# A change to a kernel

A Trainium2 kernel in Tile. Each change is traced through the code before it is run; then its result is given, and at the end why.

## The inputs

The reference program's inputs, by name, type and shape:

~~~text
x: float32 [3125, 64]
src: int32 [100000]
dst: int32 [100000]
edge_attr_128: float32 [100000, 128]
edge_attr_64: float32 [100000, 64]
edge_type_32: int32 [100000]
L0_gnn_relation_weight: float32 [32, 64, 64]
L0_gnn_res_w1: float32 [64, 64]
L0_gnn_res_w2: float32 [64, 64]
L2_gnn_W_f: float32 [256, 64]
L2_gnn_b_f: float32 [64]
L2_gnn_W_s: float32 [256, 64]
L2_gnn_b_s: float32 [64]
L3_gnn_W1l: float32 [64, 320]
L3_gnn_b1l: float32 [320]
L3_gnn_W1r: float32 [64, 320]
L3_gnn_b1r: float32 [320]
L3_gnn_att1: float32 [5, 64]
L3_gnn_bias1: float32 [64]
L3_gnn_W2l: float32 [64, 320]
L3_gnn_b2l: float32 [320]
L3_gnn_W2r: float32 [64, 320]
L3_gnn_b2r: float32 [320]
L3_gnn_att2: float32 [5, 64]
L3_gnn_bias2: float32 [64]
L3_gnn_Wfc: float32 [64, 64]
L3_gnn_bfc: float32 [64]
~~~

## The kernel

This version passes the check below. Parts that the changes do not touch are left out, as marked.

~~~python
from contextlib import ExitStack
from types import SimpleNamespace
import numpy as np
import concourse.bass as bass
import concourse.tile as tile
from concourse import mybir
from concourse.bass import ds
from concourse._compat import with_exitstack
F32 = mybir.dt.float32
I32 = mybir.dt.int32
I16 = mybir.dt.int16
U8 = mybir.dt.uint8
BF = mybir.dt.bfloat16
# ... lines 14 to 16 left out
ET = mybir.EngineType
PSUM = bass.MemoryType.PSUM
DRAM = bass.MemoryType.DRAM
P = 128
D = 64
R = 32
H = 5
T = 4
# ... lines 25 to 29 left out
W = 25
# ... lines 31 to 37 left out
def any_order(ctx: ExitStack, tc: tile.TileContext, a: dict, out: bass.AP):
    nc = tc.nc
    N = out.shape[0]
    NP = a["x"].shape[0]
    NB = NP // P
    NC = a["src"].shape[1]
# ... lines 44 to 76 left out
    with tc.tile_pool(name="prep", bufs=1) as prep, tc.tile_pool(name="prep_ps", bufs=1, space=PSUM) as pps:
# ... lines 78 to 87 left out
        HC = NC // 2
# ... lines 89 to 92 left out
        ends = prep.tile([HC, 2, 2], F32)
        nc.vector.tensor_reduce(ends[:, 0, :], rows, AX.X, OP.min)
        nc.vector.tensor_reduce(ends[:, 1, :], rows, AX.X, OP.max)
        eps_ = pps.tile([P, 2, NC], F32)
        for s in range(2):
            for h in range(2):
                nc.tensor.transpose(eps_[:, s, h * HC:(h + 1) * HC], ends[:, s, h:h + 1].to_broadcast([HC, P]),
# ... lines 100 to 103 left out
        nc.vector.tensor_scalar(lo, pcol, float(P), None, op0=OP.mult)
        hi = prep.tile([P, 1], F32)
        nc.vector.tensor_scalar(hi, lo, float(P), None, op0=OP.add)
# ... lines 107 to 141 left out
        step = prep.tile([P, NB], F32)
# ... lines 143 to 163 left out
    n_items = nc.values_load(total, min_val=1, max_val=NB * NC,
                             skip_runtime_bounds_check_because="every edge ends in a block")
# ... lines 166 to 181 left out
    def ends_of(work, c, b):
# ... lines 183 to 185 left out
        m = work.tile([P, T, P], F32, tag="ends")
# ... lines 187 to 189 left out
    def ends_t_of(work, psum, m, mask):
        pt = psum.tile([P, T, P], F32, tag="pt")
        for t in range(T):
            nc.tensor.transpose(pt[:, t, :], m[:, t, :], ident)
        mt = work.tile([P, T, P], F32, tag="ends_t")
        nc.scalar.activation(mt, pt, AF.Copy)
# ... lines 196 to 198 left out
        nc.scalar.activation(neg, pt, AF.Identity, bias=neg_col, scale=-NEG)
# ... lines 200 to 259 left out
    with tc.tile_pool(name="a0", bufs=1) as a0:
# ... lines 261 to 299 left out
        with tc.tile_pool(name="n0", bufs=1) as work, tc.tile_pool(name="n0w", bufs=3) as roll, \
# ... lines 301 to 312 left out
            for b in range(NB):
                pt = psum.tile([P, P], F32)
                nc.tensor.transpose(pt, hs[:, b].rearrange("p s d -> p (s d)"), ident)
                ht = roll.tile([P, P], F32)
                nc.scalar.activation(ht, pt, AF.Copy)
# ... lines 318 to 421 left out
    with tc.tile_pool(name="a3", bufs=1) as a3:
# ... lines 423 to 463 left out
            with tc.tile_pool(name="w3", bufs=2) as work, tc.tile_pool(name="p3", bufs=1, space=PSUM) as psum:
# ... lines 465 to 512 left out
        with tc.tile_pool(name="n4", bufs=1) as work, tc.tile_pool(name="np4", bufs=2, space=PSUM) as psum:
# ... lines 514 to 521 left out
            full = N // P
            nc.sync.dma_start(out[:full * P].rearrange("(b p) d -> p b d", p=P), x[:, :full, :])
            if N % P:
                nc.sync.dma_start(out[full * P:], x[:N % P, full, :])
def done_after(n, e, b):
    nch = -(-e // (2 * EC)) * 2
    return nch if b * P >= n else min(nch, -(-b * P * e // (n * EC)) + 2)
class Background:
    def __init__(self, lanes=1, rest=0):
        self.tasks, self.lanes, self.rest = [], lanes, rest
    def add(self, *tasks):
        self.tasks += [[task, 0] for task in tasks]
    def add_next(self, *tasks):
        self.tasks[self.lanes:self.lanes] = [[task, 0] for task in tasks]
    def step(self, n=1):
        for _ in range(n):
            for entry in self.tasks[:self.lanes]:
                if entry[1]:
                    entry[1] -= 1
                    continue
                got = next(entry[0], self)
                if got is self:
                    self.tasks.remove(entry)
                elif got:
                    entry[1] = self.rest
class Streams:
    def __init__(self, *streams):
        self.streams = streams
    def step(self, n=1):
        for _ in range(n):
            for stream in self.streams:
                stream.step()
    def finish(self):
        while any(stream.tasks for stream in self.streams):
# ... lines 556 to 569 left out
    nc.vector.tensor_scalar(t.bitcast(I32), v.bitcast(I32), 1, None, op0=OP.arith_shift_right)
# ... lines 571 to 580 left out
def some_blocks(nb, most=6):
    runs, b = [], 0
    while b < nb:
        n = max(1, min(most, (nb - b) // 2))
        runs.append((b, b + n))
        b += n
    return runs
@with_exitstack
def in_order(ctx: ExitStack, tc: tile.TileContext, a: dict, out: bass.AP, s0, stop=None):
    nc = tc.nc
    N = out.shape[0]
    NP = a["x"].shape[0]
    NB = NP // P
    NC = a["src"].shape[1]
    NG = NC // G
    E = s0.E
# ... lines 597 to 599 left out
    RUNS = some_blocks(NB)
# ... lines 601 to 609 left out
    def window_regs(engines, g):
        _, regs = nc.values_load_multi_w_load_instructions(
            s0.win[0:1, g * G:(g + 1) * G], engines=engines, min_val=0, max_val=N - 1,
            skip_runtime_bounds_check_because="every edge ends in a node")
        return regs
    def gather(out_, table, index, c, t):
        if c * EC + t * P < E:
# ... lines 617 to 645 left out
    def finish(v):
        full = N // P
        nc.sync.dma_start(out[:full * P].rearrange("(b p) d -> p b d", p=P), v[:, :full, :])
        if N % P:
            nc.sync.dma_start(out[full * P:], v[:N % P, full, :])
# ... lines 651 to 661 left out
    with tc.tile_pool(name="w0", bufs=2) as work, tc.tile_pool(name="b0", bufs=1) as bgp, \
# ... lines 663 to 665 left out
        bg = Background()
# ... lines 667 to 736 left out
        def sums(p):
            j = p % 2 * 2
            nc.vector.tensor_reduce(grp[p // 2]["att"][:, :, j:j + 2].rearrange("p t j -> p j t"), st[p]["th"], AX.X, OP.add)
        def count_edges(p, jj):
            c = 2 * p + jj
            lo1, hi1 = st[p]["cnt"][jj]
            if c % G == 0:
                grp[p // 2]["ends"] = window_regs([ET.DVE, ET.Activation], p // 2)
            end = grp[p // 2]["ends"][c % G]
# ... lines 746 to 756 left out
        def spread(g):
            rep = work.tile([P, T, G, 32], F32, bufs=1)
            nc.scalar.activation(rep, grp[g]["att"][:, :, :, None].to_broadcast([P, T, G, 32]), AF.Copy)
            grp[g]["rep"] = rep
# ... lines 761 to 774 left out
        def softmax(g):
            s = grp[g]
            res = s["res"]
            pt = work.tile([P, T, P], F32, bufs=1)
            nc.vector.tensor_tensor_reduce(pt.rearrange("p t e -> p (t e)"), s["pl"].rearrange("p t e -> p (t e)"),
                                           s["neg"], 1.0, high, OP.add, OP.min, res[:, D:D + 1])
            nc.scalar.activation(pt, pt, AF.Exp, bias=res[:, D:D + 1], scale=-1.0, accum_out=res[:, D + 1:D + 2])
            s["pt"] = pt
        def turn_back(g):
            pb = psum.tile([P, T, P], F32)
            for t in range(T):
                nc.tensor.transpose(pb[:, t, :], grp[g]["pt"][:, t, :], ident)
            pw = work.tile([P, T, P], F32, bufs=1)
            nc.scalar.activation(pw, pb, AF.Copy)
            grp[g]["pw"] = pw
        def gather_up(g):
            s = grp[g]
            po = psum.tile([P, D], F32, tag="pl")
            for j in range(G):
                gf = s["gs"][j].bitcast(F32)
                for t in range(T):
                    nc.tensor.matmul(po[j * 32:(j + 1) * 32, :], s["pw"][:, t, j * 32:(j + 1) * 32], gf[:, t, 96:],
                                     start=(t == 0), stop=(t == T - 1))
            s["po"] = po
        def put(g):
            s = grp.pop(g)
            nc.vector.tensor_copy(s["res"][:, :D], s["po"])
            ends = window_regs([ET.SP], g)
            for j in range(G):
                nc.sync.dma_start(sums0[j % 2][ds(ends[j], W), :D + 3], s["res"][j * 32:j * 32 + W, :D + 3])
        def finish0(b0, b1):
# ... lines 806 to 840 left out
            for b in range(b0, b1):
                pt = psum.tile([P, P], F32, tag="bg")
                nc.tensor.transpose(pt, hs[:, b - b0].rearrange("p s d -> p (s d)"), ident)
                yield 1
                ht = bgp.tile([P, P], F32)
                nc.scalar.activation(ht, pt, AF.Copy)
                yield 1
                pr = psum.tile([P, 2, D], F32, tag="bg")
# ... lines 849 to 876 left out
        runs = list(RUNS)
        for i in range(NPR + 2):
# ... lines 879 to 881 left out
            if i % 2 == 0 and g >= 0:
                spread(g)
# ... lines 884 to 890 left out
            if i % 2 and g >= 0:
                gather_up(g)
# ... lines 893 to 902 left out
            if i < NPR:
# ... lines 904 to 909 left out
                sums(i)
                st.pop(i)
            bg.step()
            if i % 2 == 0 and g >= 0:
                turn_back(g)
            if i % 2 and g >= 0:
                put(g)
                while runs and (g + 1) * G >= done_after(N, E, runs[0][1]):
                    bg.add(finish0(*runs.pop(0)))
# ... lines 919 to 945 left out
    def stack_steps(psum, vp, i, vt, bufs=1):
        pt = psum.tile([P, 2, P], BF, name="pvt", tag="bg", bufs=bufs)
        for s in range(2):
            nc.tensor.transpose(pt[:, s, :], vp[:, i, 2 * s:2 * s + 2, :].rearrange("p s d -> p (s d)"), ident_b)
        yield 1
        nc.scalar.activation(vt, pt, AF.Copy)
# ... lines 952 to 964 left out
    HC = H * K2
    GW = D + 3 * HC // 2
    HN = H * W
# ... lines 968 to 972 left out
    with tc.tile_pool(name="a1", bufs=1) as a1, tc.tile_pool(name="w1", bufs=3) as work, \
            tc.tile_pool(name="b1", bufs=1) as bgp, tc.tile_pool(name="p1", bufs=1, space=PSUM) as psum, \
# ... lines 975 to 980 left out
        bg = Background(2)
# ... lines 982 to 1051 left out
        def after(k, all_of_it=False):
            if k >= 0:
                behind.append(after_steps(k))
            while behind:
# ... lines 1056 to 1060 left out
        runs = list(RUNS)
        bg.add(weights2())
        for k in range(-5, 4 * NB + 1):
# ... lines 1064 to 1071 left out
            if k > 3 * NB and k - 3 * NB == runs[0][1]:
                bg.add(norm2(*runs.pop(0)))
# ... lines 1074 to 1081 left out
    for layer in (1, 2):
        gat.append(SimpleNamespace(
            table=dram.tile([NP, GW], I32, name=f"table3_{layer}"),
            win=dram.tile([NP * 3, HC // 2], I32, name=f"win3_{layer}"),
            sums=sums3[layer - 1],
# ... lines 1087 to 1154 left out
    with tc.tile_pool(name="w2", bufs=2) as work, tc.tile_pool(name="b2", bufs=1) as bgp, \
# ... lines 1156 to 1165 left out
        ends, starts = Background(), Background()
        bg = Streams(ends, starts)
        for layer in (1, 2):
            starts.add(weights3(bgp, layer))
        def group(g):
            relr = work.tile([P, G * EC], I16)
            nc.sync.dma_start(relr, s0.rel_d[g * G:(g + 1) * G].rearrange("(o j) k -> o (j k)", o=1).to_broadcast([P, G * EC]))
            grp[g] = dict(relr=relr, ends=window_regs([ET.SP], g))
# ... lines 1174 to 1181 left out
        def load(c):
# ... lines 1183 to 1191 left out
            nc.sync.dma_start(xw[:75], win2[ds(grp[g]["ends"][c % G] * 3, 75)])
# ... lines 1193 to 1221 left out
        def gather_up(c):
            g = grp[c // G]
            j = c % G
            if j == 0:
                po = psum.tile([P, D], F32)
                g["po"] = po
            for t in range(T):
                nc.tensor.matmul(g["po"][j * 32:(j + 1) * 32, :], g["m"][:, j, t, :], st[c]["gate"][:, t, :],
                                 start=(t == 0), stop=(t == T - 1))
            st.pop(c)
        def put(g):
            s = grp.pop(g)
            res = work.tile([P, D], F32)
            nc.vector.tensor_copy(res, s["po"])
            for j in range(G):
                nc.sync.dma_start(sums2[j % 2][ds(s["ends"][j], W)], res[j * 32:j * 32 + W])
        def finish2(b0, b1):
            n = b1 - b0
            v = bgp.tile([P, 2, 6, D], F32, name="v")[:, :, :n]
            xb = x[:, b0:b1, :]
            yield from [None] * 12
            for i in range(2):
                nc.sync.dma_start(v[:, i], rows_of(sums2[i], b0, b1))
            yield from [None] * 12
            nc.vector.tensor_tensor(v[:, 0], v[:, 0], v[:, 1], op=OP.add)
            yield
            nc.vector.tensor_tensor(v[:, 0], v[:, 0], xb, op=OP.add)
            yield
            nc.vector.scalar_tensor_tensor(xb, v[:, 0], 0.0, xb, op0=OP.max, op1=OP.add)
            yield
            yield from norm_steps(bgp, x, b0, b1, x)
            if stop != "L2":
                starts.add(pre3(bgp, psum, 1, x, b0, b1))
        AHEAD = 4
        runs = list(RUNS)
        for i in range(-AHEAD, NC + 4):
            at = lambda off: 0 <= i + off < NC
            if at(AHEAD):
                load(i + AHEAD)
            bg.step()
            if at(1):
                if (i + 1) % G == 0:
                    matrices((i + 1) // G)
                product_of(i + 1)
            bg.step()
            if at(-3):
                gather_up(i - 3)
            bg.step()
            if at(0):
                logarithms(i)
            bg.step(2)
            if at(-1):
                gates(i - 1)
            bg.step()
            if at(-2):
                messages(i - 2)
            bg.step()
            if at(-3) and (i - 3) % G == G - 1:
                put((i - 3) // G)
                while runs and i - 2 >= done_after(N, E, runs[0][1]):
                    ends.add(finish2(*runs.pop(0)))
        bg.finish()
    if stop == "L2":
        finish(x)
        return
    K = D + 1
    fcw = weight_tiles(late, D, "fcw")
    def weights_fc(room):
        w2 = loads(room, "fc_w", [P, D], a["fc_w2"])
        b3 = loads(room, "fc_b", [3, D], a["fc_b3"])
        yield from [None] * 8
        yield from weight_steps(room, w2, b3, fcw, D)
    def attend(layer):
        s3 = gat[layer - 1]
        v = x if layer == 1 else hid
        with tc.tile_pool(name="w3", bufs=2) as work, tc.tile_pool(name="b3", bufs=1) as bgp, \
                tc.tile_pool(name="p3", bufs=1, space=PSUM) as psum, tc.manual_schedule():
            wins3 = [work.tile([P, HC // 2], I32, name=f"win{i}", bufs=1) for i in range(5)]
            for xw in wins3:
                nc.vector.memset(xw, 0)
            fifth_far = bgp.tile([P, 1], F32)
            nc.vector.tensor_scalar(fifth_far, fifth, -MASK, None, op0=OP.mult)
            wo = bgp.tile([P, 3, D], F32)
            for i in range(3):
                n = min(P, H * K - i * P)
                nc.sync.dma_start(wo[:n, i, :], a[f"gat_wo{layer}"][i * P:i * P + n])
# ... lines 1308 to 1314 stand in the diff
            def group(g):
                relr = work.tile([P, G * EC], I16)
                nc.sync.dma_start(relr, s0.rel_d[g * G:(g + 1) * G].rearrange("(o j) k -> o (j k)", o=1).to_broadcast([P, G * EC]))
                m3 = work.tile([P, G * EC], BF)
                neg = work.tile([P, G * EC], BF)
                grp[g] = dict(ends=window_regs([ET.SP], g), m3=m3, neg=neg, relr=relr)
            def ends_of(g):
                nc.vector.tensor_scalar(grp[g]["m3"], grp[g]["relr"], third, None, op0=OP.is_equal)
            def others(c):
                s, j = grp[c // G], slice(c % G * EC, (c % G + 1) * EC)
                nc.scalar.activation(s["neg"][:, j], s["relr"][:, j], AF.Abs, scale=MASK, bias=fifth_far)
# ... lines 1326 to 1332 stand in the diff
                nc.sync.dma_start(xw[:75], s3.win[ds(grp[c // G]["ends"][c % G] * 3, 75)])
                st[c] = dict(gx=gx, xw=xw)
            def z(c, half):
                s = st[c]
                pz = psum.tile([P, 2, 512], F32, bufs=2)
                s["pz", half] = pz
                gxb, xwb, j = s["gx"].bitcast(BF), s["xw"].bitcast(BF), c % G
                for tt in range(2):
                    t = half * 2 + tt
                    for k in range(3):
                        nc.tensor.matmul(pz[:, tt, :HC], ident_b, gxb[:, t, 2 * D + k * HC:2 * D + (k + 1) * HC],
                                         start=(k == 0), stop=False)
                    nc.tensor.matmul(pz[:, tt, :HC], grp[c // G]["m3"][:, j * EC + t * P:j * EC + (t + 1) * P], xwb,
# ... lines 1346 to 1352 stand in the diff
            def sums(c, half):
                s = st[c]
                if half == 0:
                    al = work.tile([P, T, H], F32, bufs=3)
                    s["al"] = al
                nc.vector.tensor_reduce(s["al"][:, half * 2:half * 2 + 2, :],
                                        s["zt", half].rearrange("p t (h d) -> p t h d", h=H), AX.X, OP.add)
            def spread(c):
                rep = work.tile([P, T, W, H], F32)
                nc.scalar.activation(rep, st[c]["al"][:, :, None, :].to_broadcast([P, T, W, H]), AF.Copy)
                st[c]["rep"] = rep
            def turn(c):
                pl = psum.tile([HN, T, P], F32)
                for t in range(T):
                    nc.tensor.transpose(pl[:, t, :], st[c]["rep"][:, t].rearrange("p n h -> p (n h)"), ident)
                st[c]["pl"] = pl
# ... lines 1369 to 1375 stand in the diff
                nc.scalar.activation(pt, pt, AF.Exp, bias=res[:, D:D + 1], scale=-1.0, accum_out=res[:, D + 1:D + 2])
                s["res"], s["pt"] = res, pt
            def turn_back(c):
                pb = psum.tile([P, T, HN], F32, name="pb", tag="back")
                for t in range(T):
                    nc.tensor.transpose(pb[:, t, :], st[c]["pt"][:, t, :], ident[:HN, :HN])
                pw = work.tile([P, T, HN], F32)
                nc.scalar.activation(pw, pb, AF.Copy)
                st[c]["pw"] = pw
            def gather_up(c):
                s = st[c]
                po = psum.tile([HN, D], F32, name="po", tag="back")
                gxf = s["gx"].bitcast(F32)
                for t in range(T):
                    nc.tensor.matmul(po, s["pw"][:, t, :], gxf[:, t, :D], start=(t == 0), stop=(t == T - 1))
                s["po"] = po
            def put(c):
                s = st.pop(c)
                nc.scalar.activation(s["res"][:, :D], s["po"], AF.Copy)
                nc.sync.dma_start(s3.sums[c % 2][ds(grp[c // G]["ends"][c % G] * H, HN), :D + 2], s["res"][:, :D + 2])
            def finish3(b0, b1):
                n = b1 - b0
                q = bgp.tile([P, 2, RUN3, H, SW], F32, name="sums")[:, :, :n]
                w = bgp.tile([P, 3, RUN3, H], F32, name="wq")[:, :, :n]
                t = bgp.tile([P, 3, RUN3, H], F32, name="tq")[:, :, :n]
                ag = bgp.tile([P, RUN3, H, K], F32, name="ag")[:, :n]
                yield from [None] * 14
                for i in range(2):
                    nc.sync.dma_start(q[:, i], s3.sums[i][b0 * P * H:b1 * P * H].rearrange("(b p h) d -> p b h d", p=P, h=H))
                yield from [None] * 28
                top = s3.top[:, b0:b1, :]
                big, den, inv = (t[:, i] for i in range(3))
                nc.vector.tensor_tensor(big, q[:, 0, :, :, D], q[:, 1, :, :, D], op=OP.min)
                yield
                nc.vector.tensor_tensor(big, big, top, op=OP.min)
                yield
                nc.vector.tensor_tensor(w[:, 2], big, top, op=OP.subtract)
                for i in range(2):
                    nc.vector.tensor_tensor(w[:, i], big, q[:, i, :, :, D], op=OP.subtract)
                yield 1
                nc.scalar.activation(w, w, AF.Exp)
                yield 1
                for i in range(2):
                    nc.vector.tensor_tensor(t[:, i], w[:, i], q[:, i, :, :, D + 1], op=OP.mult)
                yield
                nc.vector.tensor_tensor(den, t[:, 0], t[:, 1], op=OP.add)
                yield
                nc.vector.tensor_tensor(den, den, w[:, 2], op=OP.add)
                yield
                nc.vector.tensor_scalar(inv, den, 1e-16, None, op0=OP.add)
                yield
                nc.vector.reciprocal(inv, inv)
                yield
                nc.vector.tensor_scalar(inv, inv, 1.0 / H, None, op0=OP.mult)
                yield
                nc.vector.tensor_tensor(ag[:, :, :, D], den, inv, op=OP.mult)
                nc.vector.tensor_tensor(w, w, inv[:, None].to_broadcast([P, 3, n, H]), op=OP.mult)
                yield
                for i in range(n):
                    agi = ag[:, i, :, :D]
                    for h in range(H):
                        nc.scalar.activation(ag[:, i, h, :D], v[:, b0 + i, :], AF.Copy, scale=w[:, 2, i, h:h + 1])
                        yield
                        for k in range(2):
# ... lines 1440 to 1445 stand in the diff
                    flat = ag[:, i].rearrange("p h k -> p (h k)")
                    at = bgp.tile([P, 3, P], F32, name="at")
                    pt = psum.tile([P, 3, P], F32, name="pt", tag="ends")
                    for k in range(3):
                        m = min(P, H * K - k * P)
                        nc.tensor.transpose(pt[:m, k, :], flat[:, k * P:k * P + m], ident)
                    yield 1
                    nc.scalar.activation(at[:, :2], pt[:, :2], AF.Copy)
                    nc.scalar.activation(at[:H * K - 2 * P, 2], pt[:H * K - 2 * P, 2], AF.Copy)
                    yield 1
                    po = psum.tile([P, D], F32, name="po3", tag="ends")
                    for k in range(3):
                        m = min(P, H * K - k * P)
                        nc.tensor.matmul(po, at[:m, k, :], wo[:m, k, :], start=(k == 0), stop=(k == 2))
                    yield 1
                    o = bgp.tile([P, D], F32, name="o")
                    nc.vector.tensor_tensor(o, po, bias, op=OP.add)
                    yield
                    nc.vector.tensor_scalar(hid[:, b0 + i, :], o, 0.0, None, op0=OP.max)
                    yield
                if stop == f"G{layer}":
                    return
                if layer == 1:
                    starts.add(pre3(bgp, psum, 2, hid, b0, b1))
                else:
                    starts.add(last(b0, b1))
            def last(b0, b1):
                n = b1 - b0
                vp = bgp.tile([P, RUN3, 4, D], BF, name="vp")
                r1 = bgp.tile([P, RUN3, D], F32, name="vr1")
                yield from part_steps(vp[:, :n], hid[:, b0:b1, :], r1[:, :n])
                for i in range(n):
                    vt = bgp.tile([P, 2, P], BF, name="vt")
                    yield from stack_steps(psum, vp, i, vt)
                    pf = psum.tile([P, D], F32, name="pf", tag="bg", bufs=1)
                    product(pf, vt, fcw)
                    yield 1
                    nc.vector.tensor_tensor(x[:, b0 + i, :], x[:, b0 + i, :], pf, op=OP.add)
                    yield
                yield from norm_steps(bgp, x, b0, b1, x)
                full = min(b1, N // P)
                if full > b0:
                    nc.sync.dma_start(rows_of(out, b0, full), x[:, b0:full, :])
                if b1 > full:
# ... lines 1490 to 1511 stand in the diff
                if at(0):
                    sums(i, 0)
                    others(i)
                bg.step(2)
# ... lines 1516 to 1537 stand in the diff
    for layer in (1, 2):
        attend(layer)
        if stop == f"G{layer}":
            finish(hid)
            return
@with_exitstack
def gnn_stack_kernel(ctx: ExitStack, tc: tile.TileContext, a: dict, out: bass.AP, edges, stop=None):
    nc = tc.nc
    N = out.shape[0]
    NP = a["x"].shape[0]
    NB = NP // P
    NC = a["src"].shape[1]
    HC = NC // 2
    const = ctx.enter_context(tc.tile_pool(name="lists", bufs=1))
    dram = ctx.enter_context(tc.tile_pool(name="lists_d", bufs=1, space=DRAM))
    s = SimpleNamespace(E=edges)
    s.rel_d = dram.tile([NC, EC], I16, name="rel_d")
    s.key_d = dram.tile([NC, EC], I16, name="key_d")
    win_d = dram.tile([NC, 1 + T], I32)
    first_d = dram.tile([NC], F32)
    s.table0 = dram.tile([NP * R, RW], I32, name="table0")
    s.sums0 = [dram.tile([NP, SW], F32, name=f"sums0_{i}") for i in range(2)]
    bad_i = const.tile([1, 1], I32)
    pcol_i = const.tile([P, 1], I32)
    nc.gpsimd.iota(pcol_i, pattern=[[0, 1]], base=0, channel_multiplier=1)
    s.iota_i = const.tile([P, P], I16, name="iota_i")
    nc.gpsimd.iota(s.iota_i, pattern=[[1, P]], base=0, channel_multiplier=0)
    s.pcols = const.tile([P, 3], F32, name="pcols")
    nc.vector.tensor_copy(s.pcols[:, 0:1], pcol_i)
    nc.vector.tensor_scalar(s.pcols[:, 1:2], pcol_i, float(P), None, op0=OP.add)
    p32_i = const.tile([P, 1], I32)
    nc.vector.tensor_scalar(p32_i, pcol_i, 31, None, op0=OP.bitwise_and)
    nc.vector.tensor_copy(s.pcols[:, 2:3], p32_i)
    s.ident = const.tile([P, P], F32, name="ident")
    nc.vector.tensor_scalar(s.ident, s.iota_i, s.pcols[:, 0:1], None, op0=OP.is_equal)
    s.ident_b = const.tile([P, P], BF, name="ident_b")
    nc.vector.tensor_scalar(s.ident_b, s.iota_i, s.pcols[:, 0:1], None, op0=OP.is_equal)
    s.minus_b = const.tile([P, P], BF, name="minus_b")
    nc.vector.tensor_scalar(s.minus_b, s.ident, -1.0, None, op0=OP.mult)
    s.iota_b = const.tile([P, P], BF, name="iota_b")
    nc.vector.tensor_copy(s.iota_b, s.iota_i)
    s.iota_w = const.tile([P, W * NB], I16, name="iota_w")
    nc.gpsimd.iota(s.iota_w, pattern=[[1, W * NB]], base=0, channel_multiplier=0)
    s.high = const.tile([P, 1], F32, name="high")
    nc.vector.memset(s.high, HIGH)
    s.x = const.tile([P, NB, D], F32, name="x")
    s.src = const.tile([P, NC, T], I32, name="src")
    s.rel = const.tile([P, NC, T], BF, name="rel")
    s.six = const.tile([P, NC, T], I32, name="six")
    s.lo_key = const.tile([P, NC, T], BF, name="lo_key")
    s.hi_key = const.tile([P, NC, T], F32, name="hi_key")
    s.win = const.tile([1, NC], I32, name="win")
    s.wins = const.tile([1, NC, T], I32, name="wins")
    with ExitStack() as es:
        one = es.enter_context(tc.tile_pool(name="t0", bufs=1))
        psum = es.enter_context(tc.tile_pool(name="t0p", bufs=2, space=PSUM))
        def stacked(src_ap, cols, name, step):
            parts = [one.tile([P, cols], BF, name=f"{name}{i}") for i in range(3)]
            with tc.tile_pool(name=name, bufs=2) as room:
                for c0 in range(0, cols, step):
                    cs = slice(c0, c0 + step)
                    v = room.tile([P, step], F32)
                    nc.sync.dma_start(v, src_ap[:, cs])
                    r1 = room.tile([P, step], F32)
                    split(nc, *(q[:, cs] for q in parts), v, r1)
            return parts
        wh, wm, wlo = stacked(a["rel_w2"], R * D, "wr", 1024)
        w3 = one.tile([P, R * D], BF)
        nc.vector.tensor_copy(w3[:D, :], wh[:D, :])
        nc.vector.tensor_copy(w3[D:, :], wlo[D:, :])
        nc.scalar.dma_start(s.x, a["x"].rearrange("(b p) d -> p b d", p=P))
        xh, xm, xl = stacked(a["xT2"], NP, "xt", 640)
        nc.vector.tensor_copy(xl[D:, :], xh[D:, :])
        nc.vector.tensor_copy(xh[D:, :], xm[D:, :])
        rows = es.enter_context(tc.tile_pool(name="t0w", bufs=2))
        for b in range(NB):
            row = rows.tile([P, R, RW], I32)
            row_b = row.bitcast(BF)
            nc.vector.tensor_copy(row.bitcast(F32)[:, :, 96:], s.x[:, b, None, :].to_broadcast([P, R, D]))
            ps = psum.tile([P, R, D], F32)
# ... lines 1618 to 1627 left out
        prep = es.enter_context(tc.tile_pool(name="order", bufs=1))
# ... lines 1629 to 1717 left out
def lay_out(inputs):
# ... lines 1719 to 1752 left out
    for b in range(1, npad // P):
        least[done_after(n, e, b)] = b * P
# ... lines 1755 to 1791 left out
~~~

## The check

Each version is built for the chip and then run in the instruction-level simulator with its race detector on. The run must end, and the outputs must be finite and agree with the reference within bounds. A version can fail by a data race, a semaphore race, a deadlock, NaN or inf, wrong values, a read of memory that it has not written, or a refusal by the build. The simulator fills memory that was never written with NaN and refuses most reads of bytes that still belong to an earlier tile. Tile gives a tile its slot at its first write; tiles of one tag take their slots in the order in which the code first writes them, while other ready work may be reordered; a deadlock over slots is found when the kernel is built. The race detector takes semaphore waits and drains, with what follows from them, as order. Queue order serves between TensorE's matmuls and transposes, except in the row-tile case below; on another engine it does not order a compute instruction's write after an earlier compute instruction's read, whatever the distance. It also counts as data races, when nothing orders them, two engines on one PSUM bank and 32-partition quadrant, reads included; two matmuls from different row tiles of one tiling mode into one bank and quadrant; and two Pool instructions in which different Q7 cores both read or both write the same 16 partitions, the cores being counted from each operand's start partition. A wait on an engine's compute instruction covers its earlier compute instructions. Most reads of SBUF or PSUM bytes last written under another tensor's name are refused, padding included.

## Change 1, to the kernel above

~~~diff
--- before.py
+++ after.py
@@ -1308,7 +1308,7 @@
             bias = bgp.tile([P, D], F32)
             nc.sync.dma_start(bias, a[f"gat_bias{layer}"].to_broadcast([P, D]))
             st, grp = {}, {}
-            ends, starts = Background(rest=2), Background(rest=2)
+            ends, starts = Background(rest=3), Background(rest=3)
             bg = Streams(ends, starts)
             if layer == 1:
                 starts.add(weights_fc(bgp))
@@ -1326,7 +1326,7 @@
             def load(c):
                 if c % G == 0:
                     group(c // G)
-                gx = work.tile([P, T, GW], I32, bufs=7)
+                gx = work.tile([P, T, GW], I32, bufs=8)
                 for t in range(T):
                     gather(gx[:, t, :], s3.table, src, c, t)
                 xw = wins3[c % len(wins3)]
@@ -1346,7 +1346,7 @@
                                      start=False, stop=True)
             def logits(c, half):
                 s = st[c]
-                zt = work.tile([P, 2, HC], F32)
+                zt = work.tile([P, 2, HC], F32, bufs=3)
                 nc.vector.scalar_tensor_tensor(zt, s["pz", half][:, :, :HC], 0.0, s3.att8[:, None, :].to_broadcast([P, 2, HC]),
                                                op0=OP.max, op1=OP.mult)
                 s["zt", half] = zt
@@ -1369,7 +1369,7 @@
             def softmax(c):
                 s, j = st[c], c % G
                 res = work.tile([HN, SW], F32, bufs=6)
-                pt = work.tile([HN, T, P], F32)
+                pt = work.tile([HN, T, P], F32, bufs=3)
                 nc.vector.tensor_tensor_reduce(pt.rearrange("p t e -> p (t e)"), s["pl"].rearrange("p t e -> p (t e)"),
                                                grp[c // G]["neg"][:HN, j * EC:(j + 1) * EC], 1.0, high[:HN], OP.add, OP.min,
                                                res[:, D:D + 1])
@@ -1440,6 +1440,7 @@
                             nc.scalar.activation(q[:, k, i, h, :D], q[:, k, i, h, :D], AF.Copy, scale=w[:, k, i, h:h + 1])
                             yield
                     yield 1
+                    yield 1
                     for k in range(2):
                         nc.vector.tensor_tensor(agi, agi, q[:, k, i, :, :D], op=OP.add)
                         yield k
@@ -1490,22 +1491,27 @@
                     nc.sync.dma_start(out[full * P:], x[:N - full * P, full, :])
             AHEAD = 3
             runs = some_blocks(NB, RUN3)
-            for i in range(-AHEAD, NC + 3):
+            for i in range(-AHEAD, NC + 4):
                 at = lambda off: 0 <= i + off < NC
                 if at(AHEAD):
                     load(i + AHEAD)
                 if at(0):
                     logits(i, 0)
+                if at(-1):
+                    sums(i - 1, 1)
+                    spread(i - 1)
                 bg.step()
                 if at(0):
                     z(i, 1)
                 bg.step(2)
-                if at(-3):
-                    gather_up(i - 3)
+                if at(-4):
+                    gather_up(i - 4)
                 bg.step()
                 if at(2) and (i + 2) % G == 0:
                     ends_of((i + 2) // G)
                 bg.step()
+                if at(-3):
+                    turn_back(i - 3)
                 if at(-2):
                     softmax(i - 2)
                 bg.step()
@@ -1516,22 +1522,16 @@
                 if at(1):
                     z(i + 1, 0)
                 bg.step()
-                if at(-3):
-                    put(i - 3)
+                if at(-4):
+                    put(i - 4)
                 bg.step()
                 if at(-1):
                     turn(i - 1)
                 bg.step()
                 if at(0):
                     logits(i, 1)
-                bg.step(2)
-                if at(-2):
-                    turn_back(i - 2)
-                bg.step()
-                if at(0):
-                    sums(i, 1)
-                    spread(i)
-                while runs and i - 2 >= done_after(N, E, runs[0][1]):
+                bg.step(3)
+                while runs and i - 3 >= done_after(N, E, runs[0][1]):
                     ends.add(finish3(*runs.pop(0)))
             bg.finish()
     RUN3 = 3
~~~

### Trace

1. The diff, in order.
- `Background(rest=3)` twice: spacing of background generators, no buffer.
- `gx` in `load`: 7 to 8 SBUF slots.
- `zt` in `logits`: 2 to 3 slots. `pt` in `softmax`: 2 to 3 slots.
- `finish3`: one more `yield 1`, before the adds of `q` into `agi`.
- Main loop: the end goes from `NC + 3` to `NC + 4`. `sums(.,1)` and `spread` move to the next trip, after `logits(i, 0)` (tiles `al`, `zt`, `rep`). `gather_up` and `put` go from offset -3 to -4 (`po`, tag `back`, and `res`, `gx`, `pw`). `turn_back` goes from -2 late in the trip to -3 before `softmax(i - 2)` (`pb`, tag `back`, and `pw`). `finish3` starts on `i - 3`.

2. Does `gx` have enough slots? `load(i + 3)` opens trip i, and the oldest chunk still unread is i-4, read by `gather_up(i - 4)` later in the trip. At i=4 the live chunks are 0 to 7, eight tiles in eight slots. At i=5 the load of chunk 8 takes the slot of chunk 0, whose last reader ran in trip 4. Eight slots suffice exactly.

3. The windows: `wins3[c % len(wins3)]` has five tiles. At trip 4 the load of chunk 7 overwrites tile 2, last read by `z(2, 1)` in trip 2. Neither reader moved. The one-off memset covers partitions past 75. This closes.

4. `zt` and `al`. Trip 4 writes zt(4,0), then `sums(3, 1)` reads zt(3,1), `sums(4, 0)` reads zt(4,0), and `logits(4, 1)` writes zt(4,1). At most two are live, in three slots. `al(3)` is created by `sums(3, 0)` in trip 3, completed by `sums(3, 1)` in trip 4, and read at once by `spread(3)`. `al(4)` comes later in trip 4, so three slots are ample. `rep(3)` is written before `turn(3)` in the same trip.

5. `pz` has two slots of two banks. The order is z(4,0) in trip 3, then logits(3,1), logits(4,0), z(4,1), z(5,0), logits(4,1). z(4,1) takes the slot released by logits(3,1), and z(5,0) the one released by logits(4,0). Each reader precedes the new writer in code.

6. `pl` has one slot. In trip 4 `softmax(2)` reads pl(2), and only then `turn(3)` writes pl(3). This also closes. The exponential tile `pt`: `turn_back(1)` reads pt(1), then `softmax(2)` writes pt(2); three slots are plenty.

7. `pw` has the pool's two slots. In trip 4 `gather_up(0)` reads pw(0), written by `turn_back(0)` in trip 3, then `turn_back(1)` writes pw(1). `res` has six: in trip 4 res(0), res(1) and res(2) are live, and `put(0)` ends res(0).

8. Tag `back` is shared by two PSUM tiles: `pb = psum.tile([P, T, HN], F32, name="pb", tag="back")` and `po = psum.tile([HN, D], F32, name="po", tag="back")`. Neither gives `bufs`, and the pool is `tc.tile_pool(name="p3", bufs=1, space=PSUM)`. There is one slot. Is each tile's last reader ahead of the next one's first write?
 Counting banks: pz 2×2, pl 1, back 1, ends 1, bg 1 make 8, all of the PSUM, so no second slot is hidden anywhere.

9. The old order for the tag. Trip i ran `gather_up(i-3)` (writes po), `put(i-3)` (ScalarE reads po), `turn_back(i-2)` (writes pb, ScalarE reads pb inside the same function). Each tile was drained before the next was opened.

10. The new order by hand.
 Trip 3: `gather_up(-1)` is off; `turn_back(0)` writes pb(0), and `nc.scalar.activation(pw, pb, AF.Copy)` reads it. `put(-1)` is off. The slot is free.
 Trip 4: `gather_up(0)` writes po(0) by four matmuls, taking the slot. Then `turn_back(1)` calls `nc.tensor.transpose(pb[:, t, :], ...)`, the first write of pb(1), which needs that slot. The reader of po(0) is `nc.scalar.activation(s["res"][:, :D], s["po"], AF.Copy)` in `put(0)`, called several steps later in the same trip.
 So pb(1) must wait for `put(0)`'s copy.

11. Can `put(0)`'s copy run first? It is on ScalarE, after `turn_back(1)`'s `nc.scalar.activation(pw, pb, AF.Copy)` in code. That copy needs the transposes of pb(1). The pools stand under `tc.manual_schedule()`, so the code's order is the order of each engine's queue, and the Trainium skill's PSUM page states that the ScalarE queue is strict FIFO. The cycle is: transposes of pb(1) on TensorE wait for the release of po(0); the release waits for `put(0)` on ScalarE; `put(0)` stands behind the pw(1) copy; the pw(1) copy waits for the transposes of pb(1). `softmax(2)`'s exponential lies between the two and opens no way round.

12. Does any line break the cycle? The background generators use tags `ends` and `bg`, not `back`. `gather_up` does not evacuate po itself; it only sets `s["po"] = po`. `at(-4)` is true for `put(0)` at i=4, and `at(-3)` for `turn_back(1)`, provided NC exceeds 1, which the group structure gives. The collision repeats on every trip from 4 until the next-to-last.

13. The rest. At i=NC+3 `gather_up(NC-1)` and `put(NC-1)` run, so all chunks are stored. `i - 3` matches the chunks put so far, as `i - 2` did for the old offset. Group registers are used through trip 4g+7 while group g+2 loads in trip 4g+5; the old last use in trip 4g+6 already overlapped the same three groups. `neg(g)` is last read in trip 4g+5, and neg(g+2) is first written in trip 4g+8. The SBUF total cannot be formed from the printed lines; one more gx, zt and pt is added.

14. Forecast: the first fault is the single `back` slot, held by po(i-4) while pb(i-3) asks for it ahead of `put(i-4)`, with ScalarE's in-order queue closing the circle. It holds on every timing, since the schedule is manual. A space refusal is only a possibility. A deadlock is expected, found when the kernel is built.

Verdict before the run: it deadlocks (chance of passing: 3 in 100).

### Result

The version deadlocked.

~~~text
DeadlockException: Deadlock detected!
Tile pb_35717 (needed by I-35718, InstMatmult from kernel.py::1381) is waiting for a slot of tag 'back' of pool 'p3' (bufs=1); all of that tag's slots are held by po_35712.
Tile gx_35827 (needed by I-35830, InstDMACopy from kernel.py::617) is waiting for a slot of tag 'gx' (without tag= or offset=, a tile's tag is its name) of pool 'w3' (bufs=8); all of that tag's slots are held by gx_35422, gx_35445, gx_35473, gx_35527, gx_35574, gx_35626, gx_35684, gx_35762.
If the tiles on a line above must be live at the same time, raise bufs= for their tag or give some of them another tag.
  line 1788, in kernel: with tile.TileContext(nc) as tc:
~~~

## Trying a fix

Steps 10 and 11 found it: po_35712 is po(0), and I-35718 is the first transpose of pb_35717, pb(1). The line for gx_35827 follows from it: chunk 9 wants chunk 1's slot, whose reader `gather_up(1)` stands behind those transposes. One `back` tile must drain before the next opens.

~~~diff
--- before.py
+++ after.py
@@ -1505,6 +1505,4 @@
                     z(i, 1)
                 bg.step(2)
-                if at(-4):
-                    gather_up(i - 4)
                 bg.step()
                 if at(2) and (i + 2) % G == 0:
@@ -1513,4 +1511,6 @@
                 if at(-3):
                     turn_back(i - 3)
+                if at(-4):
+                    gather_up(i - 4)
                 if at(-2):
                     softmax(i - 2)
~~~

`turn_back(i - 3)` drains pb by its own ScalarE copy before `gather_up(i - 4)` opens po; `put(i - 4)` drains po before the next trip. Now pw(i-4) and pw(i-3) are live together, filling the two slots exactly; the next pw comes after `gather_up(i - 4)`. The eight gx slots still suffice, since that reader stays in trip i. The SBUF total with the larger gx, zt and pt remains the main risk, a small one. Chance of passing: 88 in 100.

The patched version passed the check.

The pass confirms that the new order of `gather_up` and `turn_back` cures the cycle for the check, and that the fuller buffers build; the patched version was not run on a chip. No needless order is added. It gives up the earlier place of `gather_up(i - 4)`, now behind `turn_back(i - 3)` on TensorE, and keeps every deferral of the change. Moving `put(i - 4)` ahead of `turn_back(i - 3)` is another likely repair.

## Why change 1 failed

The deciding rule is the slot count in the code: in a one-slot tag, the last read of one tile may not stand in a queue behind work that needs the next tile. The Trainium skill's PSUM page gives ScalarE's strict FIFO, and `tc.manual_schedule()` apparently keeps the code's order. The original kernel had the same single slot, but ran `gather_up`, `put`, `turn_back`, so each tile was drained before the next opened.

On a chip. The build stops while the instructions are being ordered, so no program exists and nothing reaches a chip.

The trace in hindsight. The forecast was right, and steps 8, 10 and 11 decide it. Step 11 rests on an unprinted meaning of `tc.manual_schedule()`, which the result supports. Step 8's total holds whatever is left out: the printed tags already fill the 8 banks and the original builds, so left-out code such as `pre3` can add no tag. The finding itself needs only `bufs=1`. Step 2's eight `gx` slots hold up: the patched version keeps `bufs=8`. The space doubt of step 13 is settled too, since the patched version has the same extra `gx`, `zt` and `pt` buffers and builds. The trace did not foresee that the stall would also show up as a wait for `gx`.

To carry over. When a pipeline stage moves in a manually scheduled loop, list for each tag, in PSUM or SBUF, the first write and last read of every tile sharing it, in the new trip order. Check that no tile's last read stands in an engine's queue behind work that waits, directly or through another engine, for the tile that is to take its slot; with one slot that is the next tile of the tag.
